# A change to a kernel

A Trainium2 kernel in raw Bass. Each change is traced through the code before it is run; then its result is given, and at the end why.

## The inputs

The reference program's inputs, by name, type and shape:

~~~text
L0_attn_x: float32 [16, 256, 128]
L0_attn_w_qkv: float32 [384, 128]
L0_attn_b_qkv: float32 [384]
L0_attn_w_proj: float32 [128, 128]
L0_attn_b_proj: float32 [128]
L0_attn_pos_independent: float32 [32, 2]
L0_ffn_Wqkv: float32 [6, 128, 3072]
L0_ffn_q_scale: float32 [6, 64]
L0_ffn_k_scale: float32 [6, 64]
L0_ffn_Wo: float32 [6, 1024, 128]
L0_ffn_ln_g: float32 [6, 128]
L0_ffn_ln_b: float32 [6, 128]
L0_ffn_W1: float32 [6, 128, 682]
L0_ffn_b1: float32 [6, 682]
L0_ffn_W2: float32 [6, 341, 128]
L0_ffn_b2: float32 [6, 128]
~~~

## The kernel

This version passes the check below. Parts that the changes do not touch are left out, as marked.

~~~python
from contextlib import ExitStack
import concourse.bass as bass
import numpy as np
from concourse import mybir
F32 = mybir.dt.float32
BF16 = mybir.dt.bfloat16
F32R = mybir.dt.float32r
ALU = mybir.AluOpType
ACT = mybir.ActivationFunctionType
AX = mybir.AxisListType.X
P = 128
B, T, D = 16, 256, 128
TQ = T // P
H = 16
# ... lines 15 to 18 left out
HD = 64
HPC = P // HD
NCH = H // HPC
L = 6
WIN = 32
FI = 341
FC = 3
KB = P + WIN
SPAN = P + KB
# ... lines 28 to 31 left out
SWAP = [(r + 16) % 32 for r in range(32)]
ORDER = [16 * a + r if r < 16 else HD // 2 + 16 * a + r - 16 for a in range(2) for r in range(32)]
C_ID, C_CAUSAL, C_LOCAL, C_COS, C_SIN, C_BLK, C_CEN, C_ONE, C_POS = 0, 128, 512, 800, 1312, 1824, 1952, 2080, 2081
C_N = C_POS + 2 * P
A_Q, A_K, A_V, A_P, A_N = 0, 512, 1024, 1152, 1280
V_BQ, V_BK, V_BV, V_BP, V_POS, V_N = 0, 4, 8, 9, 10, 11
WCH = 2 * P
W_V = NCH * WCH
# ... lines 40 to 46 stand in the diff
F_O = 0
F_1 = F_O + NCH * P
F_G = F_1 + 2 * FC * P
F_B = F_G + 1
F_B1 = F_B + 1
F_2 = F_B1 + 2 * FC
F_B2 = F_2 + FC * P
WF_N = F_B2 + 1
def sequence_kernel(nc, x, consts, toeplitz, hope_w, hope_v, attn_w, ffn_w, out):
    with ExitStack() as ctx:
        def sb(name, shape, dt=F32):
            return ctx.enter_context(nc.sbuf_tensor(name, shape, dt))
        def sem(name):
            return ctx.enter_context(nc.semaphore(name))
        stream = sb("stream", [P, B * T])
# ... lines 62 to 65 left out
        wf = sb("wf", [P, WF_N])
        identb = sb("identb", [P, P], BF16)
        causalb = sb("causalb", [P, S0W], BF16)
        localb = sb("localb", [P, SPAN], BF16)
        mean_w = sb("mean_w", [P, P])
        eps = sb("eps", [P, 1])
        dev = sb("dev", [P, T])
        dsq = sb("dsq", [P, T])
        logv = sb("logv", [P, T])
        rstd = sb("rstd", [P, T])
        xn = sb("xn", [P, T])
        first = ExitStack()
        def sb0(name, shape, dt=F32):
            return first.enter_context(nc.sbuf_tensor(name, shape, dt))
# ... lines 80 to 94 left out
        first.close()
        wh = sb("wh", [P, W_V], F32R)
        wr = sb("wr", [P, W_V], F32R)
        wvh = sb("wvh", [P, NCH * P], F32R)
        wvr = sb("wvr", [P, NCH * P], F32R)
        xh = sb("xh", [P, 2, T], F32R)
        xr = sb("xr", [P, 2, T], F32R)
        cosw = sb("cosw", [P, 2 * T])
        sinw = sb("sinw", [P, 2 * T])
        sq = sb("sq", [P, 2 * T])
# ... lines 105 to 110 left out
        rq = sb("rq", [P, 2, 4])
        nb = sb("nb", [P, 2, 4])
        psum = sb("psum", [P, 2, 4])
        rec = sb("rec", [P, 2, 4])
        pp = sb("pp", [P, 2, HPC, SPAN])
        pt = sb("pt", [P, 2, HPC, TQ, KB])
        vs = sb("vs", [P, TQ, NCH, HPC, HD])
        aot = sb("aot", [P, 2, NCH, T])
        wo = sb("wo", [P, NCH * P])
        w1g = sb("w1g", [P, 2 * FC * P])
        w1h = sb("w1h", [P, 2 * FC * P], F32R)
        w1r = sb("w1r", [P, 2 * FC * P], F32R)
# ... lines 123 to 129 stand in the diff
        fact = sb("fact", [P, FC, T])
        fh = sb("fh", [P, FC, T])
        def bank(name):
            return ctx.enter_context(nc.psum_tensor(name, [P, 512], F32))
        QK, YY, NV, TT, OO, FF = [bank(n) for n in ("QK", "YY", "NV", "TT", "OO", "FF")]
        SS = ctx.enter_context(nc.psum_tensor("SS", [P, 2, 512], F32))
        S0, S1 = SS[:, 0, :], SS[:, 1, :]
        ident = cst[:, C_ID:C_ID + P]
# ... lines 138 to 150 left out
        qk_done = sem("qk_done")
        v_done = sem("v_done")
        s_done = sem("s_done")
        n_done = sem("n_done")
        t_done = sem("t_done")
        pv_done = sem("pv_done")
        y_done = sem("y_done")
        cen_done = sem("cen_done")
        fvar_done = sem("fvar_done")
        b1_done = sem("b1_done")
        w1_done = sem("w1_done")
        w2_done = sem("w2_done")
# ... lines 163 to 178 left out
        qkx_ready = sem("qkx_ready")
        kr_ready = sem("kr_ready")
        rq_ready = sem("rq_ready")
        max_ready = sem("max_ready")
        nb_ready = sem("nb_ready")
        ptp_ready = sem("ptp_ready")
        rec_ready = sem("rec_ready")
        xm_ready = sem("xm_ready")
        xs2_ready = sem("xs2_ready")
        fxn_ready = sem("fxn_ready")
        w1g_ready = sem("w1g_ready")
        b1_ready = sem("b1_ready")
        fval_ready = sem("fval_ready")
        xnew_ready = sem("xnew_ready")
# ... lines 193 to 202 left out
        sq_ready = sem("sq_ready")
# ... lines 204 to 208 left out
        fdsq_ready = sem("fdsq_ready")
        flog_ready = sem("flog_ready")
        frstd_ready = sem("frstd_ready")
        nh_ready = sem("nh_ready")
        w1h_ready = sem("w1h_ready")
        fgate_ready = sem("fgate_ready")
        fact_ready = sem("fact_ready")
# ... lines 216 to 218 left out
        low_ready = sem("low_ready")
        vlow_ready = sem("vlow_ready")
        xr_ready = sem("xr_ready")
        qks_ready = sem("qks_ready")
        qkr_ready = sem("qkr_ready")
        sc_ready = sem("sc_ready")
        nr_ready = sem("nr_ready")
        w1r_ready = sem("w1r_ready")
        fh_ready = sem("fh_ready")
# ... lines 228 to 238 left out
        FIRST = 1
        block = ctx.enter_context(nc.Block())
        def slot(t, n):
            return t[:, bass.ds(n * T, T)]
# ... lines 243 to 251 left out
        def present(p, lag, k0, k1):
            return k0 if p >= lag else k1
        def pipeline(eng, step):
            def sequence(l, s, par, k1, k2, role=None, more=True):
                if role == "first":
                    at = (0, B - 1, B - 2, 1)
                elif role == "second":
                    at = (1, 0, B - 1, 2)
                elif role == "last":
                    at = (B - 1, B - 2, B - 3, 0 if more else None)
                else:
                    at = (s, s - 1, s - 2, s + 1)
                for p in range(NCH):
                    step(l, l * B + s, at, p, True, k1, k2, role, par)
            def middle(l):
                with eng.Fori(1, B // 2 - 1) as h:
                    for par in range(2):
                        sequence(l, 2 * h + par, par, True, True)
                sequence(l, B - 2, 0, True, True)
            sequence(0, 0, 0, False, False, "first")
            sequence(0, 1, 1, True, False, "second")
            with eng.Fori(0, L - 1) as l:
                middle(l)
                sequence(l, B - 1, 1, True, True, "last")
                sequence(l + 1, 0, 0, True, True, "first")
                sequence(l + 1, 1, 1, True, True, "second")
            middle(L - 1)
# ... lines 279 to 285 stand in the diff
            def load_x(g):
                w = B // 4
                return sp.dma_start(stream[:, g * w * T:(g + 1) * w * T].rearrange("p (b t) -> p b t", t=T),
                                    x[g * w:(g + 1) * w].rearrange("b p t -> p b t"))
            load_x(0).then_inc(x0_in, 16)
            sp.dma_start(hv[:, :], hope_v).then_inc(hope_in, 16)
            sp.dma_start(hw[:, :], hope_w).then_inc(hope_in, 16)
# ... lines 293 to 297 left out
            sp.dma_start(wf[:, F_O:F_1], ffn_w[0, :, F_O:F_1]).then_inc(wo_in, 16)
            sp.dma_start(wf[:, F_1:F_2], ffn_w[0, :, F_1:F_2]).then_inc(w1_in, 16)
            sp.dma_start(wf[:, F_2:WF_N], ffn_w[0, :, F_2:WF_N]).then_inc(w2_in, 16)
            for l in range(1, L):
                sp.wait_ge(low_ready, l * NCH + FIRST)
# ... lines 303 to 307 left out
                sp.dma_start(wf[:, F_O:F_1], ffn_w[l, :, F_O:F_1]).then_inc(wo_in, 16)
                sp.wait_ge(w1g_ready, l + FIRST)
                sp.wait_ge(b1_done, l + FIRST)
                sp.wait_ge(b1_ready, l + FIRST)
                sp.dma_start(wf[:, F_1:F_2], ffn_w[l, :, F_1:F_2]).then_inc(w1_in, 16)
                sp.wait_ge(w2_done, l * B + FIRST)
                sp.wait_ge(xnew_ready, l * B + FIRST)
                sp.dma_start(wf[:, F_2:WF_N], ffn_w[l, :, F_2:WF_N]).then_inc(w2_in, 16)
# ... lines 316 to 321 left out
        def _(pe):
            mm = nc.tensor.matmul
            for own in (pos_done, mean_done, var_done, q0_done, k0_done, v0_done, s0_done, t0_done, pv0_done,
                        aot0_done, y0_done, qk_done, v_done, s_done, n_done, pv_done, t_done, y_done,
                        cen_done, fvar_done, b1_done, w1_done, w2_done):
                pe.sem_inc(own, FIRST)
            def mean(src, e):
                pe.wait_ge(log_ready, e + FIRST)
                mm(FF[:, 0:T], mean_w[:, :], src, start=True, stop=True).then_inc(mean_done, 1)
            def variance(e):
                pe.wait_ge(dsq_ready, e + 1 + FIRST)
                mm(FF[:, 0:T], mean_w[:, :], dsq[:, :], start=True, stop=True).then_inc(var_done, 1)
            def q_project(b, r):
                pe.wait_ge(k0_ready, 2 * b + r + FIRST)
                for i in range(2):
                    c = 2 * r + i
                    last = mm(YY[:, i * T:(i + 1) * T], hw[:, A_Q + c * P:A_Q + (c + 1) * P], xn[:, :],
                              start=True, stop=True)
                last.then_inc(q0_done, 1)
            def k_project(b, r):
                pe.wait_ge(q0_ready, 2 * b + r + 1 + FIRST)
                for i in range(2):
                    c = 2 * r + i
                    last = mm(YY[:, i * T:(i + 1) * T], hw[:, A_K + c * P:A_K + (c + 1) * P], xn[:, :],
                              start=True, stop=True)
                last.then_inc(k0_done, 1)
            def prepare():
                pe.wait_ge(setup_ready, 1 + FIRST)
                pe.wait_ge(x0_in, 16)
                mean(slot(stream, 0), 0)
# ... lines 352 to 354 left out
                for c in range(2):
                    last = mm(OO[:, c:c + 1], cst[0:64, C_POS + c * P:C_POS + (c + 1) * P],
# ... lines 357 to 362 left out
            def body(b, prev, nxt):
                def scores0(h):
                    c, s = h // HPC0, STRIP * (h % HPC0)
                    sc = (S0, S1)[h % 2]
# ... lines 367 to 371 left out
                    if h < 8:
# ... lines 373 to 376 left out
                        mm(sc[:, 0:S0W], identr[:, :], tr[:, ts], start=True, stop=False)
                        mm(sc[:, 0:S0W], identr[:, :], th[:, ts], start=False, stop=False)
                    else:
                        mm(sc[:, 0:S0W], identb[:, :], causalb[:, :], start=True, stop=False)
                    mm(sc[:, 0:P], qh[s:s + STRIP, c, 0:P], kh[s:s + STRIP, c, 0:P], start=False, stop=False)
                    mm(sc[:, P:S0W], qh[s:s + STRIP, c, P:T], kh[s:s + STRIP, c, :],
                       start=False, stop=True).then_inc(s0_done, 1)
                for h in range(H):
# ... lines 385 to 389 left out
                    if h == SLOT_V:
                        if prev:
                            pe.wait_ge(aot0_ready, b - 1 + FIRST)
                        for t in range(TQ):
                            last = mm(NV[:, t * P:(t + 1) * P], xn[:, t * P:(t + 1) * P], hw[:, A_V:A_V + P],
# ... lines 395 to 405 left out
                    if prev and h == SLOT_MEAN2:
                        pe.wait_ge(x1_ready, b + FIRST)
                        mean(slot(skip, b - 1), 2 * b)
                    if prev and h == SLOT_VAR2:
                        variance(2 * b)
                    if nxt and h == SLOT_MEAN1:
                        if not prev:
                            pe.wait_ge(x_in, 48)
                        mean(slot(stream, b + 1), 2 * b + 1)
# ... lines 415 to 421 left out
            def transposes0(b, h, prev):
                tb = (TT, QK)[h % 2]
# ... lines 424 to 429 left out
            def values0(b, h):
# ... lines 431 to 436 left out
                mm(o[:, 0, hh, :], pt0[:, h % 2, 0:P], v0[:, 0, hh, :], start=True, stop=True)
                mm(o[:, 1, hh, :], pt0[:, h % 2, P:2 * P], v0[:, 0, hh, :], start=True, stop=False)
                mm(o[:, 1, hh, :], pt0[:, h % 2, 2 * P:3 * P], v0[:, 1, hh, :], start=False, stop=True)\
# ... lines 440 to 445 left out
            def project(b, e):
                pe.wait_ge(log_ready, e + FIRST)
                pe.wait_ge(aot0_ready, b + 1 + FIRST)
                mm(FF[:, 0:T], hw[:, A_P:A_P + P], aot0[:, :], start=True, stop=True).then_inc(y0_done, 1)
            def finish():
                transposes0(B, -1, True)
                values0(B, -2)
                values0(B, -1)
                output(B - 1)
                project(B - 1, 2 * B - 1)
                pe.wait_ge(x1_ready, B + FIRST)
                mean(slot(skip, B - 1), 2 * B - 1)
                variance(2 * B - 1)
# ... lines 459 to 464 stand in the diff
                    pe.wait_ge(kr_ready, G - 1 + FIRST)
                    for sc in (S0, S1):
                        mm(sc[:, 0:SPAN], identb[:, :], localb[:, :], start=True, stop=False)
                    for i, sc in enumerate((S0, S1)):
                        f = HD * i
                        mm(sc[:, 0:P], qkr[f:f + HD, par, 0:P], kr[f:f + HD, par, 0:P], start=False, stop=False)
                    for i, sc in enumerate((S0, S1)):
                        f = HD * i
# ... lines 473 to 492 stand in the diff
                    if k0 and p in LATER:
                        pe.wait_ge(v_ready, 4 * n + LATER[p] + FIRST)
                    elif p == 0:
                        pe.wait_ge(v_ready, 4 * n + FIRST)
                    for i in range(HPC):
                        for t in range(TQ):
                            k, at_key = TQ * i + t, KB * t
# ... lines 500 to 506 stand in the diff
                                  start=(j == 0), stop=(j == FC - 1))
                    last.then_inc(w2_done, 1)
                if k2 and p < 3:
# ... lines 510 to 519 stand in the diff
                    if role == "first":
                        pe.wait_ge(vlow_ready, l * 2 + h + 1 + FIRST)
                    if present(p, 4, k0, k1):
                        pe.wait_ge(pt_ready, G - 3 + FIRST)
                    pe.wait_ge(v_ready, 4 * n + g + FIRST)
                    ts, ws = slice(t * P, (t + 1) * P), slice(h * VH, (h + 1) * VH)
                    mm(TT[:, :], xh[:, odd, ts], wvr[:, ws], start=True, stop=False)
                    mm(TT[:, :], xr[:, odd, ts], wvh[:, ws], start=False, stop=False)
                    mm(TT[:, :], xh[:, odd, ts], wvh[:, ws], start=False, stop=True).then_inc(v_done, 1)
                if present(p, 5, k0, k1):
                    c = (p - 5) % NCH
                    pe.wait_ge(aot_ready, G - 4 + FIRST)
                    if c == 0:
                        if role == "first":
                            pe.wait_ge(wo_ready, l + 1 + FIRST)
                        if k1:
                            pe.wait_ge(xs2_ready, n + FIRST)
                    last = mm(YY[:, 0:T], wo[:, c * P:(c + 1) * P], aot[:, odd if p >= 5 else 1 - odd, c, :],
                              start=(c == 0), stop=(c == NCH - 1))
                    if c == NCH - 1:
                        last.then_inc(y_done, 1)
                if present(p, 4, k0, k1):
                    par, c = p % 2, (p - 4) % NCH
                    pe.wait_ge(pt_ready, G - 3 + FIRST)
                    pe.wait_ge(ptp_ready, G - 3 + FIRST)
# ... lines 545 to 549 left out
                    for i in range(HPC):
                        mm(OO[i * HD:(i + 1) * HD, 0:KB], vs[:, 0, c, i, :], pt[:, par, i, 0, :],
                           start=True, stop=False, skip_group_check=True)
                    for i in range(HPC):
                        last = mm(OO[i * HD:(i + 1) * HD, P:T], vs[:, 1, c, i, :], pt[:, par, i, 1, 0:P],
                                  start=False, stop=True, skip_group_check=True)
                    last.then_inc(pv_done, 1)
                if role == "second" and p == 6:
                    pe.wait_ge(w1_in, l * 16 + 16)
                    pe.wait_ge(rq_ready, G + FIRST)
                    for c in range(2 * FC):
                        last = mm(NV[:, B1_AT + c:B1_AT + c + 1], wf[:, F_1 + c * P:F_1 + (c + 1) * P],
                                  wf[:, F_B:F_B + 1], start=True, stop=True)
                    last.then_inc(b1_done, 1)
# ... lines 564 to 569 stand in the diff
                                  start=True, stop=True)
                    last.then_inc(n_done, 1)
                if role == "second" and p == 7:
                    pe.wait_ge(w1r_ready, l + 1 + FIRST)
                    pe.wait_ge(w2_in, l * 16 + 16)
            def up(m, j):
                pe.wait_ge(nr_ready, m + 1 + FIRST)
                if j:
                    pe.wait_ge(fval_ready, m * FC + j + FIRST)
                for i in range(2):
                    c = (2 * j + i) * P
                    o = FF[:, i * T:(i + 1) * T]
                    mm(o, w1r[:, c:c + P], nh[:, :], start=True, stop=False)
                    mm(o, w1h[:, c:c + P], nr[:, :], start=False, stop=False)
                    last = mm(o, w1h[:, c:c + P], nh[:, :], start=False, stop=True)
                last.then_inc(w1_done, 1)
            pipeline(pe, step)
        @block.vector
        def _(dve):
            v = nc.vector
            for own in (setup_ready, casts_ready, hbias_ready, dev_ready, ln_ready, k0_ready, v0_ready,
                        max0_ready, pt0_ready, rec0_ready, ao0_ready, x1_ready, tables_ready, clear_ready, v_ready,
                        qkc_ready, qkx_ready, kr_ready, rq_ready, max_ready, nb_ready, ptp_ready, rec_ready,
                        xm_ready, xs2_ready, fxn_ready, w1g_ready, b1_ready, fval_ready, xnew_ready, total_ready):
                dve.sem_inc(own, FIRST)
            def centre(src, e):
                dve.wait_ge(mean_done, e + 1 + FIRST)
                dve.wait_ge(ln_ready, e + FIRST)
                v.tensor_tensor(dev[:, :], src, FF[:, 0:T], ALU.subtract).then_inc(dev_ready, 1)
            def scale(dst, e):
                dve.wait_ge(rstd_ready, e + 1 + FIRST)
                v.tensor_tensor(dst, dev[:, :], rstd[:, :], ALU.mult).then_inc(ln_ready, 1)
            v.memset(mean_w[:, :], 1.0 / D)
            v.memset(eps[:, :], EPS)
            v.memset(v0[:, :, :, :], 1.0)
            v.memset(xs2[:, :], 0.0).then_inc(setup_ready, 1)
            dve.wait_ge(setup_ready, 1 + FIRST)
            centre(slot(stream, 0), 0)
            scale(xn[:, :], 0)
# ... lines 609 to 611 left out
            v.tensor_copy(localb[:, :], cst[:, C_LOCAL:C_LOCAL + SPAN]).then_inc(casts_ready, 1)
            v.tensor_copy(identr[:, :], ident).then_inc(casts_ready, 1)
            dve.wait_ge(hope_in, 32)
            v.tensor_scalar(hbias[:, 0:4], hv[:, V_BQ:V_BQ + 4], HD0 ** -0.5, cst[:, C_ONE:C_ONE + 1],
                            ALU.mult, ALU.add)
            v.tensor_copy(hbias[:, 4:6], hv[:, V_BK:V_BK + 2])
            dve.wait_ge(pos_done, 1 + FIRST)
            v.tensor_tensor(hbias[:, 6:8], OO[:, 0:2], hv[:, V_BK + 2:V_BK + 4], ALU.add).then_inc(hbias_ready, 1)
            dve.wait_ge(hbias_ready, 1 + FIRST)
            def k_evac(b, r):
                dve.wait_ge(k0_done, 2 * b + r + 1 + FIRST)
                for i in range(2):
                    c = 2 * r + i
                    last = v.tensor_scalar(kh[:, c, :], YY[:, i * T:(i + 1) * T], hbias[:, 4 + c:5 + c], None, ALU.add)
# ... lines 626 to 628 left out
            def body(b, prev, nxt):
                for h in range(H):
                    sc = (S0, S1)[h % 2]
                    dve.wait_ge(s0_done, b * H + h + 1 + FIRST)
                    v.tensor_reduce(nmax0[:, h, 0:1], sc[:, 0:P], AX, ALU.max, negate=True)
                    v.tensor_reduce(nmax0[:, h, 1:2], sc[:, P:S0W], AX, ALU.max, negate=True)\
# ... lines 635 to 647 left out
                    if prev and h == SLOT_MEAN2:
                        centre(slot(skip, b - 1), 2 * b)
                    if prev and h == SLOT_VAR2 + 1:
                        scale(slot(stream, b - 1), 2 * b)
                    if nxt and h == SLOT_MEAN1:
                        centre(slot(stream, b + 1), 2 * b + 1)
                    if nxt and h == SLOT_VAR1 + 1:
                        scale(xn[:, :], 2 * b + 1)
                    if nxt and h == SLOT_K0:
                        k_evac(b + 1, 0)
            def pt_evac(b, h, prev):
# ... lines 659 to 661 left out
                v.tensor_copy(pt0[:, h % 2, :], (TT, QK)[h % 2][:, 0:S0W]).then_inc(pt0_ready, 1)
            def normalise(b):
# ... lines 664 to 668 left out
                v.tensor_tensor(ao0[:, :, :].rearrange("p t (h e) -> p (t h) e", e=HD0), o[:, :, 0:HD0],
                                rec0[:, :].unsqueeze(2).to_broadcast([P, TQ * H, HD0]), ALU.mult)\
                    .then_inc(ao0_ready, 1)
            def add_x(b):
                dve.wait_ge(y0_done, b + 1 + FIRST)
                v.scalar_tensor_tensor(slot(skip, b), FF[:, 0:T], hv[:, V_BP:V_BP + 1], slot(stream, b),
                                       ALU.add, ALU.add).then_inc(x1_ready, 1)
            def finish():
# ... lines 677 to 679 left out
                centre(slot(skip, B - 1), 2 * B - 1)
                scale(slot(stream, B - 1), 2 * B - 1)
            attention0(dve, prepare, body, finish)
            def step(l, n, at, p, k0, k1, k2, role, odd):
                G = n * NCH + p
                if role == "first" and p == 0:
                    dve.wait_ge(wa_in, l * 16 + 16)
                    for i in range(2):
                        last = v.tensor_scalar(cosw[:, i * T:(i + 1) * T], cst[:, C_COS + i * T:C_COS + (i + 1) * T],
                                               wa[:, W_SC + 2 * i:W_SC + 2 * i + 1], None, ALU.mult)
                    last.then_inc(tables_ready, 1)
                    dve.wait_ge(tables_ready, l + 1 + FIRST)
                if present(p, 3, k0, k1):
                    dve.wait_ge(p_ready, G - 2 + FIRST)
# ... lines 694 to 711 stand in the diff
                        dve.wait_ge(qkr_ready, G - 1 + FIRST)
# ... lines 713 to 718 stand in the diff
                    dve.wait_ge(qkr_ready, G + FIRST)
                    if present(p, 3, k0, k1):
                        dve.wait_ge(s_done, G - 2 + FIRST)
                        dve.wait_ge(p_ready, G - 2 + FIRST)
                    v.scalar_tensor_tensor(kr[:, par, :], NV[:, 0:T], NORM_MAX, qkr[:, par, T:2 * T],
                                           ALU.min, ALU.mult).then_inc(kr_ready, 1)
                    v.tensor_scalar(rq[:, par, :], NV[:, T:T + 4], NORM_MAX, None, ALU.min).then_inc(rq_ready, 1)
                if role == "second" and p == 7:
# ... lines 727 to 752 stand in the diff
                    dve.wait_ge(v_done, 4 * n + g + 1 + FIRST)
                    if k1:
                        dve.wait_ge(pv_done, (n - 1) * NCH + 4 * (h + 1) + FIRST)
                    v.tensor_copy(vs[:, t, 4 * h:4 * (h + 1), :, :].rearrange("p c i e -> p (c i e)"), TT[:, :])\
                        .then_inc(v_ready, 1)
                if role == "second" and p == 5:
                    dve.wait_ge(w1_in, l * 16 + 16)
                    dve.wait_ge(w1r_ready, l + FIRST)
                    v.tensor_scalar(w1g[:, :], wf[:, F_1:F_G], wf[:, F_G:F_G + 1], None, ALU.mult)\
                        .then_inc(w1g_ready, 1)
                if role == "second" and p == 7:
                    dve.wait_ge(w2_in, l * 16 + 16)
            def value(m, j):
                dve.wait_ge(fgate_ready, m * FC + j + 1 + FIRST)
                if j == 0:
                    dve.wait_ge(fh_ready, m + FIRST)
                v.tensor_scalar(fval[:, j, :], FF[:, 0:T], b1g[:, 2 * j:2 * j + 1], None, ALU.add)\
                    .then_inc(fval_ready, 1)
            dve.wait_ge(ln_ready, 2 * B + FIRST)
            v.memset(xh[:, :, :].bitcast(F32), 0.0)
            v.memset(xr[:, :, :].bitcast(F32), 0.0)
            v.memset(pt[:, :, :, 0, P:KB], 0.0).then_inc(clear_ready, 1)
            dve.wait_ge(clear_ready, 1 + FIRST)
            pipeline(dve, step)
            dve.wait_ge(xnew_ready, L * B + FIRST)
            for g in range(4):
                w = B * T // 4
                v.tensor_tensor(skip[:, g * w:(g + 1) * w], stream[:, g * w:(g + 1) * w], skip[:, g * w:(g + 1) * w],
                                ALU.add)\
                    .then_inc(total_ready, 1)
        @block.scalar
        def _(act):
            a = nc.scalar.activation
            for own in (dsq_ready, log_ready, rstd_ready, q0_ready, p0_ready, aot0_ready, high_ready, vhigh_ready,
                        xh_ready, sq_ready, log2_ready, rn_ready, p_ready, pt_ready, aot_ready, fdsq_ready,
                        flog_ready, frstd_ready, nh_ready, w1h_ready, fgate_ready, fact_ready, wo_ready):
                act.sem_inc(own, FIRST)
            nc.scalar.preload_act_table_set("natural_log_exp_and_others")
            act.wait_ge(setup_ready, 1 + FIRST)
            def squares(e):
                act.wait_ge(dev_ready, e + 1 + FIRST)
                a(dsq[:, :], dev[:, :], ACT.Square).then_inc(dsq_ready, 1)
            def deviation(e):
                act.wait_ge(var_done, e + 1 + FIRST)
                a(logv[:, :], FF[:, 0:T], ACT.Ln, bias=eps[:, 0:1]).then_inc(log_ready, 1)
                act.wait_ge(log_ready, e + 1 + FIRST)
                a(rstd[:, :], logv[:, :], ACT.Exp, scale=-0.5).then_inc(rstd_ready, 1)
            def q_evac(b, r):
                act.wait_ge(q0_done, 2 * b + r + 1 + FIRST)
                for i in range(2):
                    c = 2 * r + i
                    last = a(qh[:, c, :], YY[:, i * T:(i + 1) * T], ACT.Identity, bias=hbias[:, c:c + 1],
# ... lines 805 to 811 left out
            def body(b, prev, nxt):
                for h in range(H):
                    sc = (S0, S1)[h % 2]
# ... lines 815 to 841 left out
            def split(k, c):
                ws = slice(c * WCH, (c + 1) * WCH)
                a(wh[:, ws], wa[:, ws], ACT.Copy).then_inc(high_ready, 1)
            def vsplit(k, h):
                ws = slice(h * VH, (h + 1) * VH)
                a(wvh[:, ws], wa[:, W_V + h * VH:W_V + (h + 1) * VH], ACT.Copy).then_inc(vhigh_ready, 1)
            def shift(m, par, src):
                a(xh[0:HD, par, :], src[0:HD, :], ACT.Copy)
                a(xh[HD:P, par, 1:T], src[HD:P, 0:T - 1], ACT.Copy).then_inc(xh_ready, 1)
            def step(l, n, at, p, k0, k1, k2, role, odd):
                G = n * NCH + p
                if present(p, 1, k0, k1):
                    act.wait_ge(n_done, G + FIRST)
                    act.wait_ge(rn_ready, G - 1 + FIRST)
# ... lines 856 to 861 stand in the diff
                        act.wait_ge(pv_done, G - 5 + FIRST)
                    a(pt[:, p % 2, :, :, 0:P], TT[:, :].rearrange("p (i t q) -> p i t q", i=HPC, t=TQ), ACT.Copy)\
                        .then_inc(pt_ready, 1)
                if k1 and p == 7:
                    act.wait_ge(fvar_done, n + FIRST)
# ... lines 867 to 891 stand in the diff
                    if present(p, 4, k0, k1):
                        act.wait_ge(t_done, G - 3 + FIRST)
                        act.wait_ge(ptp_ready, G - 3 + FIRST)
                        act.wait_ge(rec_ready, G - 3 + FIRST)
                    for i in range(HPC):
                        for t, (lo, hi) in enumerate(((0, P), (P, SPAN))):
                            k = HPC * t + i
# ... lines 899 to 904 stand in the diff
                    if k1:
                        act.wait_ge(qk_done, n * NCH + FIRST)
                        act.wait_ge(v_done, 4 * n + FIRST)
                    shift(n + 1, 1 - odd, slot(stream, at[3]))
                if role == "first" and not k1 and p + 1 < NCH:
                    split(p + 1, p + 1)
                if role == "last" and at[3] is not None:
                    if p == 0:
                        act.wait_ge(wa_in, l * 16 + 32)
                    act.wait_ge(qk_done, G + 1 + FIRST)
                    split((l + 1) * NCH + p, p)
# ... lines 916 to 918 left out
                if role == "first" and p == 4:
                    act.wait_ge(wo_in, l * 16 + 16)
                    if k1:
                        act.wait_ge(y_done, n + FIRST)
                    a(wo[:, :], wf[:, F_O:F_1], ACT.Copy).then_inc(wo_ready, 1)
                if role == "second" and p == 5:
                    act.wait_ge(w1g_ready, l + 1 + FIRST)
                    act.wait_ge(w1_done, (n - 1) * FC + FIRST)
                    a(w1h[:, :], w1g[:, :], ACT.Copy).then_inc(w1h_ready, 1)
                if role == "second" and p == 7:
                    act.wait_ge(b1_ready, l + 1 + FIRST)
                if present(p, 4, k0, k1):
                    c = (p - 4) % NCH
                    act.wait_ge(pv_done, G - 3 + FIRST)
# ... lines 933 to 938 stand in the diff
                    act.wait_ge(fact_ready, m + FIRST)
                a(fgate[:, j, :], FF[:, T:2 * T], ACT.Identity, bias=b1g[:, 2 * j + 1:2 * j + 2])\
                    .then_inc(fgate_ready, 1)
            act.wait_ge(clear_ready, 1 + FIRST)
            act.wait_ge(wa_in, 16)
            split(0, 0)
            vsplit(0, 0)
            vsplit(1, 1)
            shift(0, 0, slot(stream, 0))
            pipeline(act, step)
        @block.gpsimd
        def _(pool):
            g = nc.gpsimd
            for own in (high0_ready, bias0_ready, low_ready, vlow_ready, xr_ready, qks_ready, qkr_ready, sc_ready,
                        nr_ready, w1r_ready, fh_ready, sinw_ready):
                pool.sem_inc(own, FIRST)
            def split(k, c):
                ws = slice(c * WCH, (c + 1) * WCH)
                pool.wait_ge(high_ready, k + 1 + FIRST)
                g.tensor_tensor(wr[:, ws], wa[:, ws], wh[:, ws], ALU.subtract).then_inc(low_ready, 1)
            def vsplit(k, h):
                ws = slice(h * VH, (h + 1) * VH)
                pool.wait_ge(vhigh_ready, k + 1 + FIRST)
                g.tensor_tensor(wvr[:, ws], wa[:, W_V + h * VH:W_V + (h + 1) * VH], wvh[:, ws], ALU.subtract)\
                    .then_inc(vlow_ready, 1)
            def shift(m, par, src):
                pool.wait_ge(xh_ready, m + 1 + FIRST)
                g.tensor_tensor(xr[0:HD, par, :], src[0:HD, :], xh[0:HD, par, :], ALU.subtract).then_inc(xr_ready, 1)
                pool.wait_ge(xr_ready, 2 * m + 1 + FIRST)
                g.tensor_tensor(xr[HD:P, par, 1:T], src[HD:P, 0:T - 1], xh[HD:P, par, 1:T], ALU.subtract)\
                    .then_inc(xr_ready, 1)
                pool.wait_ge(xr_ready, 2 * m + 2 + FIRST)
            def step(l, n, at, p, k0, k1, k2, role, odd):
                G = n * NCH + p
                if role == "first" and p == 0:
                    pool.wait_ge(wa_in, l * 16 + 16)
                    for i in range(2):
                        last = g.tensor_tensor(sinw[:, i * T:(i + 1) * T], cst[:, C_SIN + i * T:C_SIN + (i + 1) * T],
# ... lines 977 to 982 stand in the diff
                    pool.wait_ge(qkx_ready, G + 1 + FIRST)
                    g.tensor_tensor(qks[:, p % 2, :], qkx[:, p % 2, :], sinw[:, :], ALU.mult).then_inc(qks_ready, 1)
                if present(p, 3, k0, k1):
                    par = (p - 3) % 2
                    for i in range(HPC):
                        for t, (lo, hi) in enumerate(((0, P), (P, SPAN))):
                            k = HPC * t + i
                            last = g.tensor_scalar(pp[:, par, i, lo:hi], pp[:, par, i, lo:hi], rec[:, par, k:k + 1], 1.0,
                                                   ALU.mult, ALU.mult)
                    last.then_inc(sc_ready, 1)
                if k0:
                    par = p % 2
                    pool.wait_ge(qks_ready, G + 1 + FIRST)
                    if p >= 2 or k1:
# ... lines 997 to 1010 stand in the diff
                    split(p + 1, p + 1)
                if role == "last" and at[3] is not None:
                    split((l + 1) * NCH + p, p)
                    if p in (3, 7):
                        vsplit((l + 1) * 2 + p // 4, p // 4)
                if role == "second" and p == 5:
                    pool.wait_ge(w1h_ready, l + 1 + FIRST)
                    g.tensor_tensor(w1r[:, :], w1g[:, :], w1h[:, :], ALU.subtract).then_inc(w1r_ready, 1)
            pool.wait_ge(toep_in, 16)
            for h in range(8):
# ... lines 1021 to 1023 left out
                g.tensor_tensor(tr[:, ts], toep[:, ts], th[:, ts], ALU.subtract).then_inc(bias0_ready, 1)
# ... lines 1025 to 1028 left out
            shift(0, 0, slot(stream, 0))
            pipeline(pool, step)
def constants():
# ... lines 1032 to 1038 left out
    d1 = i + WIN - np.arange(KB)[None]
    m0, m1 = (np.where((d >= 0) & (d <= WIN), 0.0, MASKED) for d in (d0, d1))
    c[:, C_LOCAL:C_LOCAL + SPAN] = np.concatenate([m0, m1], 1)
    c[:, C_CEN:C_CEN + P] = np.eye(P) - 1.0 / D
    half = np.arange(0, HD, 2, dtype=np.float32)
    inv_freq = (np.float32(1.0) / np.float32(10000.0) ** (half / np.float32(HD))).astype(np.float32)
# ... lines 1045 to 1047 left out
    base = ((half + np.float32(0.4 * HD)) / np.float32(1.4 * HD)).astype(np.float32)
    scale = base[None].astype(np.float64) ** ((t - T // 2) / np.float32(WIN // 2))[:, None].astype(np.float64)
    scale = np.concatenate([scale, scale], 1)
    cos, sin = np.cos(fr.astype(np.float64)), np.sin(fr.astype(np.float64))
    sign = np.where(np.arange(HD) < HD // 2, -1.0, 1.0)[None]
    for k, sc in enumerate((8.0 * scale, 1.0 / scale)):
        at = C_COS + k * T
        c[:, at:at + T] = np.tile((cos * sc).T[ORDER], (2, 1))
        at = C_SIN + k * T
        c[:, at:at + T] = np.tile((sin * sign * sc).T[ORDER], (2, 1))
    c[:, C_BLK:C_BLK + P] = np.kron(np.eye(2), np.ones((HD, HD)))
# ... lines 1059 to 1076 left out
def kernel(**inputs):
# ... lines 1078 to 1087 left out
    for at, bt, k in ((A_Q, V_BQ, 0), (A_K, V_BK, 1)):
        w = np.zeros((NC0, HPC0, STRIP, D), f)
        w[:, :, :HD0] = wqkv[k]
        hope_w[:, at:at + NC0 * P] = w.reshape(NC0 * P, D).T
# ... lines 1092 to 1100 left out
    partner = (order + HD // 2) % HD
# ... lines 1102 to 1106 left out
    for i, (nm, at) in enumerate((("q", order), ("q", partner), ("k", order), ("k", partner))):
# ... lines 1108 to 1116 left out
    for j in range(FC):
        e = min(P, FI - j * P)
        for i in range(2):
            at = i * FI + j * P
# ... lines 1121 to 1139 left out
~~~

## The check

Each version is built for the chip and then run in the instruction-level simulator with its race detector on. The run must end, and the outputs must be finite and agree with the reference within bounds. A version can fail by a data race, a semaphore race, a deadlock, NaN or inf, wrong values, a read of memory that it has not written, or a refusal by the build. The simulator fills memory that was never written with NaN and refuses most reads of bytes that still belong to an earlier tile.

## Change 1, to the kernel above

~~~diff
--- before.py
+++ after.py
@@ -40,7 +40,7 @@
 W_SC = W_V + NCH * P
 WA_N = W_SC + 4
 VH = NCH * P // 2
-VSTEP = (0, 3, 5, 7)
+VSTEP = (2, 3, 4, 7)
 LATER = {p + 1: g + 1 for g, p in enumerate(VSTEP[:-1])}
 B1_AT = 2 * P + 16
 NM_AT = SPAN + 32
@@ -123,7 +123,7 @@
         b1g = sb("b1g", [P, 2 * FC])
         nh = sb("nh", [P, T], F32R)
         nr = sb("nr", [P, T], F32R)
-        xm = sb("xm", [P, T])
+        xm = sb("xm", [P, 2, T])
         xs2 = sb("xs2", [P, T])
         fval = sb("fval", [P, FC, T])
         fgate = sb("fgate", [P, FC, T])
@@ -279,7 +279,7 @@
             sequence(L - 1, B - 1, 1, True, True, "last", more=False)
             for p in range(NCH):
                 step(L - 1, L * B, (None, B - 1, B - 2, None), p, False, True, True, None, 0)
-            for p in range(6):
+            for p in range(7):
                 step(L - 1, L * B + 1, (None, None, B - 1, None), p, False, False, True, None, 1)
         @block.sync
         def _(sp):
@@ -459,6 +459,20 @@
             attention0(pe, prepare, body, finish)
             def step(l, n, at, p, k0, k1, k2, role, odd):
                 G = n * NCH + p
+                if k0:
+                    w, qk = p * WCH, QK
+                    if role == "first":
+                        pe.wait_ge(low_ready, l * NCH + p + 1 + FIRST)
+                    if p == 0:
+                        pe.wait_ge(xr_ready, 2 * n + 2 + FIRST)
+                    pe.wait_ge(sq_ready, G + FIRST)
+                    for i in range(2):
+                        c = w + i * P
+                        o = qk[:, i * T:(i + 1) * T]
+                        mm(o, wr[:, c:c + P], xh[:, odd, :], start=True, stop=False)
+                        mm(o, wh[:, c:c + P], xr[:, odd, :], start=False, stop=False)
+                        last = mm(o, wh[:, c:c + P], xh[:, odd, :], start=False, stop=True)
+                    last.then_inc(qk_done, 1)
                 if present(p, 2, k0, k1):
                     par = p % 2
                     pe.wait_ge(p_ready, G - 2 + FIRST)
@@ -473,20 +487,9 @@
                         last = mm(sc[:, P:SPAN], qkr[f:f + HD, par, P:T], kr[f:f + HD, par, P - WIN:T],
                                   start=False, stop=True)
                     last.then_inc(s_done, 1)
-                if k0:
-                    w, qk = p * WCH, QK
-                    if role == "first":
-                        pe.wait_ge(low_ready, l * NCH + p + 1 + FIRST)
-                    if p == 0:
-                        pe.wait_ge(xr_ready, 2 * n + 2 + FIRST)
-                    pe.wait_ge(sq_ready, G + FIRST)
-                    for i in range(2):
-                        c = w + i * P
-                        o = qk[:, i * T:(i + 1) * T]
-                        mm(o, wr[:, c:c + P], xh[:, odd, :], start=True, stop=False)
-                        mm(o, wh[:, c:c + P], xr[:, odd, :], start=False, stop=False)
-                        last = mm(o, wh[:, c:c + P], xh[:, odd, :], start=False, stop=True)
-                    last.then_inc(qk_done, 1)
+                if k1 and p == 7:
+                    pe.wait_ge(fdsq_ready, n + FIRST)
+                    mm(FF[:, T:2 * T], mean_w[:, :], dsq[:, :], start=True, stop=True).then_inc(fvar_done, 1)
                 if present(p, 4, k0, k1):
                     pe.wait_ge(sc_ready, G - 3 + FIRST)
                     pe.wait_ge(pt_ready, G - 4 + FIRST)
@@ -500,7 +503,7 @@
                             last = nc.tensor.transpose(TT[:, k * P:(k + 1) * P],
                                                        pp[:, p % 2, i, at_key:at_key + P], ident)
                     last.then_inc(t_done, 1)
-                if k2 and p == 4:
+                if k2 and p == 5:
                     pe.wait_ge(fh_ready, n - 1 + FIRST)
                     for j in range(FC):
                         last = mm(FF[:, 0:T], wf[:, F_2 + j * P:F_2 + (j + 1) * P], fh[:, j, :],
@@ -510,10 +513,8 @@
                     up(n - 2, p)
                 if k1 and p == 6:
                     pe.wait_ge(xs2_ready, n + FIRST)
+                    pe.wait_ge(xnew_ready, n - 1 + FIRST)
                     mm(FF[:, 0:T], cen, xs2[:, :], start=True, stop=True).then_inc(cen_done, 1)
-                if k1 and p == 7:
-                    pe.wait_ge(fdsq_ready, n + FIRST)
-                    mm(FF[:, T:2 * T], mean_w[:, :], dsq[:, :], start=True, stop=True).then_inc(fvar_done, 1)
                 if k0 and p in VSTEP:
                     g = VSTEP.index(p)
                     h, t = g // TQ, g % TQ
@@ -564,6 +565,8 @@
                 if k0:
                     pe.wait_ge(sq_ready, G + 1 + FIRST)
                     pe.wait_ge(rq_ready, G + FIRST)
+                    if role == "second" and p == 7:
+                        pe.wait_ge(b1_ready, l + 1 + FIRST)
                     mm(NV[:, 0:T], blk, sq[:, T:2 * T], start=True, stop=True)
                     for t in range(TQ):
                         last = mm(NV[:, T + 2 * t:T + 2 * t + 2], sq[:, t * P:(t + 1) * P], cst[:, C_BLK:C_BLK + P:HD],
@@ -694,18 +697,20 @@
                     if present(p, 5, k0, k1):
                         dve.wait_ge(sc_ready, G - 4 + FIRST)
                     v.reciprocal(rec[:, (p - 3) % 2, :], psum[:, (p - 3) % 2, :]).then_inc(rec_ready, 1)
-                if k2 and p == 5:
+                if present(p, 4, k0, k1):
+                    dve.wait_ge(sc_ready, G - 3 + FIRST)
+                    if present(p, 6, k0, k1):
+                        dve.wait_ge(pv_done, G - 5 + FIRST)
+                    v.transpose(pt[P - WIN:P, p % 2, :, 0, P:KB], pp[0:WIN, p % 2, :, P:KB]).then_inc(ptp_ready, 1)
+                if k2 and 1 <= p <= 3:
+                    value(n - 2, p - 1)
+                if k2 and p == 0:
+                    dve.wait_ge(frstd_ready, n - 1 + FIRST)
+                    v.tensor_tensor(xn[:, :], FF[:, 0:T], rstd[:, :], ALU.mult).then_inc(fxn_ready, 1)
+                if k2 and p == 6:
                     dve.wait_ge(w2_done, n - 1 + FIRST)
-                    v.scalar_tensor_tensor(slot(stream, at[2]), FF[:, 0:T], wf[:, F_B2:F_B2 + 1], xm[:, :],
+                    v.scalar_tensor_tensor(slot(stream, at[2]), FF[:, 0:T], wf[:, F_B2:F_B2 + 1], xm[:, odd, :],
                                            ALU.add, ALU.add).then_inc(xnew_ready, 1)
-                if k1 and p == 5:
-                    dve.wait_ge(y_done, n + FIRST)
-                    dve.wait_ge(xnew_ready, n - 1 + FIRST)
-                    x = slot(stream, at[1])
-                    v.tensor_tensor(xm[:, :], YY[:, 0:T], x, ALU.add).then_inc(xm_ready, 1)
-                    v.tensor_tensor(xs2[0:HD, :], YY[0:HD, 0:T], x[0:HD, :], ALU.add)
-                    v.tensor_tensor(xs2[HD:P, 1:T], YY[HD:P, 0:T - 1], x[HD:P, 0:T - 1], ALU.add)\
-                        .then_inc(xs2_ready, 1)
                 if k0:
                     dve.wait_ge(qk_done, G + 1 + FIRST)
                     if p >= 2 or k1:
@@ -713,6 +718,16 @@
                     qk = QK
                     v.tensor_tensor(qkc[:, p % 2, :], qk[:, :], cosw[:, :], ALU.mult).then_inc(qkc_ready, 1)
                     v.stream_shuffle(qkx[:, p % 2, :], qk[:, :], SWAP).then_inc(qkx_ready, 1)
+                if present(p, 2, k0, k1):
+                    par = p % 2
+                    dve.wait_ge(s_done, G - 1 + FIRST)
+                    dve.wait_ge(nb_ready, G - 2 + FIRST)
+                    nm = S0[:, NM_AT:NM_AT + 4]
+                    v.tensor_reduce(nm[:, 0:2], SS[:, :, 0:P], AX, ALU.max, negate=True)
+                    v.tensor_reduce(nm[:, 2:4], SS[:, :, P:SPAN], AX, ALU.max, negate=True).then_inc(max_ready, 1)
+                    dve.wait_ge(max_ready, G - 1 + FIRST)
+                    dve.wait_ge(rq_ready, G - 1 + FIRST)
+                    v.tensor_tensor(nb[:, par, :], nm, rq[:, par, :], ALU.mult).then_inc(nb_ready, 1)
                 if present(p, 1, k0, k1):
                     par = (p - 1) % 2
                     dve.wait_ge(rn_ready, G + FIRST)
@@ -727,26 +742,13 @@
                     dve.wait_ge(b1_done, l + 1 + FIRST)
                     v.tensor_tensor(b1g[:, :], NV[:, B1_AT:B1_AT + 2 * FC], wf[:, F_B1:F_B1 + 2 * FC], ALU.add)\
                         .then_inc(b1_ready, 1)
-                if present(p, 4, k0, k1):
-                    dve.wait_ge(sc_ready, G - 3 + FIRST)
-                    if present(p, 6, k0, k1):
-                        dve.wait_ge(pv_done, G - 5 + FIRST)
-                    v.transpose(pt[P - WIN:P, p % 2, :, 0, P:KB], pp[0:WIN, p % 2, :, P:KB]).then_inc(ptp_ready, 1)
-                if k2 and 1 <= p <= 3:
-                    value(n - 2, p - 1)
-                if k2 and p == 0:
-                    dve.wait_ge(frstd_ready, n - 1 + FIRST)
-                    v.tensor_tensor(xn[:, :], FF[:, 0:T], rstd[:, :], ALU.mult).then_inc(fxn_ready, 1)
-                if present(p, 2, k0, k1):
-                    par = p % 2
-                    dve.wait_ge(s_done, G - 1 + FIRST)
-                    dve.wait_ge(nb_ready, G - 2 + FIRST)
-                    nm = S0[:, NM_AT:NM_AT + 4]
-                    v.tensor_reduce(nm[:, 0:2], SS[:, :, 0:P], AX, ALU.max, negate=True)
-                    v.tensor_reduce(nm[:, 2:4], SS[:, :, P:SPAN], AX, ALU.max, negate=True).then_inc(max_ready, 1)
-                    dve.wait_ge(max_ready, G - 1 + FIRST)
-                    dve.wait_ge(rq_ready, G - 1 + FIRST)
-                    v.tensor_tensor(nb[:, par, :], nm, rq[:, par, :], ALU.mult).then_inc(nb_ready, 1)
+                if k1 and p == 5:
+                    dve.wait_ge(y_done, n + FIRST)
+                    x = slot(stream, at[1])
+                    v.tensor_tensor(xm[:, 1 - odd, :], YY[:, 0:T], x, ALU.add).then_inc(xm_ready, 1)
+                    v.tensor_tensor(xs2[0:HD, :], YY[0:HD, 0:T], x[0:HD, :], ALU.add)
+                    v.tensor_tensor(xs2[HD:P, 1:T], YY[HD:P, 0:T - 1], x[HD:P, 0:T - 1], ALU.add)\
+                        .then_inc(xs2_ready, 1)
                 if k0 and p in VSTEP:
                     g = VSTEP.index(p)
                     h, t = g // TQ, g % TQ
@@ -856,6 +858,14 @@
                     a(lg[:, :], NV[:, 0:T + 4], ACT.Ln).then_inc(log2_ready, 1)
                     act.wait_ge(log2_ready, G + FIRST)
                     a(NV[:, 0:T + 4], lg[:, :], ACT.Exp, scale=-0.5).then_inc(rn_ready, 1)
+                if k2 and p == 0:
+                    act.wait_ge(fxn_ready, n - 1 + FIRST)
+                    act.wait_ge(w1_done, (n - 2) * FC + FIRST)
+                    a(nh[:, :], xn[:, :], ACT.Copy).then_inc(nh_ready, 1)
+                if k0:
+                    act.wait_ge(qkx_ready, G + 1 + FIRST)
+                    act.wait_ge(n_done, G + FIRST)
+                    a(sq[:, :], QK[:, :], ACT.Square).then_inc(sq_ready, 1)
                 if present(p, 4, k0, k1):
                     act.wait_ge(t_done, G - 3 + FIRST)
                     if present(p, 6, k0, k1):
@@ -867,25 +877,6 @@
                     a(logv[:, :], FF[:, T:2 * T], ACT.Ln, bias=eps[:, 0:1]).then_inc(flog_ready, 1)
                     act.wait_ge(flog_ready, n + FIRST)
                     a(rstd[:, :], logv[:, :], ACT.Exp, scale=-0.5).then_inc(frstd_ready, 1)
-                if k2 and p == 3:
-                    nc.scalar.preload_act_table_set("gelu_and_others")
-                if k0:
-                    act.wait_ge(qkx_ready, G + 1 + FIRST)
-                    act.wait_ge(n_done, G + FIRST)
-                    a(sq[:, :], QK[:, :], ACT.Square).then_inc(sq_ready, 1)
-                if k2 and p == 3:
-                    act.wait_ge(fgate_ready, (n - 1) * FC + FIRST)
-                    act.wait_ge(fh_ready, n - 2 + FIRST)
-                    a(fact[:, :, :], fgate[:, :, :], ACT.Gelu).then_inc(fact_ready, 1)
-                if k2 and p == 3:
-                    nc.scalar.preload_act_table_set("natural_log_exp_and_others")
-                if k1 and p == 6:
-                    act.wait_ge(cen_done, n + FIRST)
-                    a(dsq[:, :], FF[:, 0:T], ACT.Square).then_inc(fdsq_ready, 1)
-                if k2 and p == 0:
-                    act.wait_ge(fxn_ready, n - 1 + FIRST)
-                    act.wait_ge(w1_done, (n - 2) * FC + FIRST)
-                    a(nh[:, :], xn[:, :], ACT.Copy).then_inc(nh_ready, 1)
                 if present(p, 2, k0, k1):
                     par = p % 2
                     act.wait_ge(nb_ready, G - 1 + FIRST)
@@ -899,6 +890,9 @@
                             last = a(pp[:, par, i, lo:hi], SS[:, i, lo:hi], ACT.Exp, bias=nb[:, par, k:k + 1],
                                      scale=rq[:, par, k:k + 1], accum_out=psum[:, par, k:k + 1])
                     last.then_inc(p_ready, 1)
+                if k1 and p == 6:
+                    act.wait_ge(cen_done, n + FIRST)
+                    a(dsq[:, :], FF[:, 0:T], ACT.Square).then_inc(fdsq_ready, 1)
                 if k2 and p < 3:
                     gate(n - 2, p)
                 if p == 6 and k0 and at[3] is not None:
@@ -933,6 +927,14 @@
                     if c == 0 and k1:
                         act.wait_ge(y_done, n - 1 + FIRST)
                     a(aot[:, odd if p >= 4 else 1 - odd, c, :], OO[:, 0:T], ACT.Copy).then_inc(aot_ready, 1)
+                if k2 and p == 3:
+                    nc.scalar.preload_act_table_set("gelu_and_others")
+                if k2 and p == 3:
+                    act.wait_ge(fgate_ready, (n - 1) * FC + FIRST)
+                    act.wait_ge(fh_ready, n - 2 + FIRST)
+                    a(fact[:, :, :], fgate[:, :, :], ACT.Gelu).then_inc(fact_ready, 1)
+                if k2 and p == 3:
+                    nc.scalar.preload_act_table_set("natural_log_exp_and_others")
             def gate(m, j):
                 act.wait_ge(w1_done, m * FC + j + 1 + FIRST)
                 if j == 0:
@@ -977,6 +979,14 @@
                                                wa[:, W_SC + 2 * i + 1:W_SC + 2 * i + 2].to_broadcast([P, T]), ALU.mult)
                     last.then_inc(sinw_ready, 1)
                     pool.wait_ge(sinw_ready, l + 1 + FIRST)
+                if k2 and p == 0:
+                    pool.wait_ge(nh_ready, n - 1 + FIRST)
+                    g.tensor_tensor(nr[:, :], xn[:, :], nh[:, :], ALU.subtract).then_inc(nr_ready, 1)
+                if k2 and p == 4:
+                    pool.wait_ge(fact_ready, n - 1 + FIRST)
+                    pool.wait_ge(fval_ready, (n - 1) * FC + FIRST)
+                    pool.wait_ge(w2_done, n - 2 + FIRST)
+                    g.tensor_tensor(fh[:, :, :], fval[:, :, :], fact[:, :, :], ALU.mult).then_inc(fh_ready, 1)
                 if present(p, 3, k0, k1):
                     pool.wait_ge(rec_ready, G - 2 + FIRST)
                 if k0:
@@ -997,14 +1007,6 @@
                         pool.wait_ge(s_done, G - 1 + FIRST)
                         pool.wait_ge(kr_ready, G - 1 + FIRST)
                     g.tensor_tensor(qkr[:, par, :], qkc[:, par, :], qks[:, par, :], ALU.add).then_inc(qkr_ready, 1)
-                if k2 and p == 0:
-                    pool.wait_ge(nh_ready, n - 1 + FIRST)
-                    g.tensor_tensor(nr[:, :], xn[:, :], nh[:, :], ALU.subtract).then_inc(nr_ready, 1)
-                if k2 and p == 3:
-                    pool.wait_ge(fact_ready, n - 1 + FIRST)
-                    pool.wait_ge(fval_ready, (n - 1) * FC + FIRST)
-                    pool.wait_ge(w2_done, n - 2 + FIRST)
-                    g.tensor_tensor(fh[:, :, :], fval[:, :, :], fact[:, :, :], ALU.mult).then_inc(fh_ready, 1)
                 if p == 6 and k0 and at[3] is not None:
                     shift(n + 1, 1 - odd, slot(stream, at[3]))
                 if role == "first" and not k1 and p + 1 < NCH:
~~~

### Trace

1. The hunks, in order.
- `VSTEP` goes from (0,3,5,7) to (2,3,4,7), so `LATER` becomes {3:1, 4:2, 5:3}. This touches TT, `vs`, `v_done` and `v_ready`.
- `xm` becomes `[P, 2, T]`. The tail loop becomes `range(7)`.
- PE: the QK block precedes scores. `fvar` at p=7 moves before the transposes. The `w2` matmul goes from p=4 to p=5. `cen` gains `xnew_ready, n - 1`. A `b1_ready` wait precedes the p=7 norms. Banks: QK, SS, FF, NV.
- DVE: the pt transpose, `value` and `xn` come first. `xnew` moves to p=6. Max/nb precedes kr/rq. `xm`/`xs2` come after kr and lose the `xnew_ready` wait.
- ACT: `nh` and `sq` come before the pt copy, `dsq` follows the exps, and gelu goes to the end of p=3.
- Pool: `nr` moves to the top, and `fh` goes to p=4 at the top.

2. Does the TT rotation still hold? In sequence n, `v` g=0,1,2,3 is issued at p=2,3,4,7.
- Transposes at p=3 wait `v_ready` 4n+1, at p=4 4n+2, and at p=5 4n+3. At p=0 of the next sequence they wait 4(n+1), which is g=3 of p=7. In n=0, p=2 and 3 have no transposes, because `present(p,4)` is k1=False.
- Each `v` also waits `v_ready, 4 * n + g + FIRST`. Where transposes ran it waits `pt_ready, G - 3`, so ACT has finished reading TT. At n=0, p=4 that is `pt_ready` 1, produced by ACT at p=4. Closed.

3. Is `vs` written before its reads and after the old ones? Head pair c=0 is read at p=4 and needs g=0,1 (p=2,3). c=4 is read at p=0 of n+1 and needs g=2,3 (p=4,7).
- Overwrite of h=0 waits `pv_done` (n-1)*8+4, met in sequence n-1 at p=7.
- Overwrite of h=1 at p=4 waits (n-1)*8+8, which is the PV of c=7 at step n, p=3. PE issues that one step earlier, so p=4 is the earliest step at which this wait needs nothing from its own step.
- The `vs` wait before PV may be in the omitted lines 545 to 549. The step order puts its producers at least one step ahead.

4. Does a weight split overtake `v`? Pool's split of h=0 for the next layer is at p=3, and h=1 is at p=7, in the "last" sequence. g=1 remains at p=3 and g=3 at p=7, so the last reader of each half has not moved. The ACT guards are in omitted lines 916 to 918. Any wait satisfiable before on g=1 at p=3 is still satisfiable.

5. FF timeline for step n with k2.
- p=0: `xn` waits `frstd_ready` n-1 (ACT, step n-1, p=7). `nh`, then `nr`, then `up(0)` follow, each behind its semaphore.
- p=0..2: up and gate. p=1..3: value. `up(j)` waits `fval_ready` m*3+j, given by `value(j-1)` at DVE p=j. That waits gate j-1 at ACT p=j-1. No loop.
- p=3: gelu waits `fgate_ready` (n-1)*3. Its set is loaded before it and the log/exp set after it. Only Ln and Exp after it need the second. p=4: `fh` waits `fact_ready` n-1, `fval_ready` and `w2_done` n-2.
- p=5: `w2` waits `fh_ready` n-1, hence every gate and value read of FF is over. p=6: `xnew` waits `w2_done` n-1. `cen` waits `xnew_ready` n-1 before writing FF[:,0:T]. Without that wait PE would overwrite FF while DVE reads it, so the new line closes it.
- `dsq` waits `cen_done` n, and `fvar` waits `fdsq_ready` n and writes only columns T:2T. The Trainium skill's PSUM page says a starting matmul clears written bits of the bank, not data, so the centred values survive to `xn`. n=1: `xnew_ready` 0+FIRST is already met.

6. `xm` halves: step n writes `xm[:, 1 - odd, :]` for item n-1, and step n+1 reads `xm[:, odd, :]`, the same half since parity flips. Across a layer boundary the parities run 1, 0, 1. The tail uses 0 and 1. The half written at n, p=5 was last read at n-1, p=6.
- Is that ordered without the removed wait? `cen` of step n-1 waits `xnew_ready` n-2, and DVE then waits `y_done` n, from a later PE matmul. The PSUM page states matmuls complete in program order. Closed.
- The RAW on `xm` passes through `xs2_ready`, `cen` and later `w2_done`. DVE is a strict FIFO, and the `xs2` increment is two instructions later. The `stream` slot read as `x` was rewritten some 15 steps earlier, covered by the same `cen` chain.

7. Can the late `xm` at p=5 deadlock YY? PE's c=0 projection at p=5 waits `xs2_ready` n. DVE first needs `qk_done` G+1 and `s_done` G-1 (both earlier in PE's step), `rn_ready` G (from `n_done` G of PE step G-1), `qkr_ready` G of Pool's previous step, and `y_done` n from PE p=4. None comes from PE's PV or norms of p=5. PE's p=5 `w2` also precedes it and needs only Pool p=4. Closed.

8. QK before scores: QK waits `sq_ready` G, with DVE's reads inside it, since `sq` waits `qkx_ready`. Scores wait `p_ready` G-2 and `kr_ready` G-1, both of step G-1. ACT `sq` ahead of the pt copy waits `qkx_ready` G+1, and DVE reaches that after `xnew` at p=6, whose `w2` was issued at p=5. PE's later wait on `pt_ready` G-3 therefore has no cycle. `nh` ahead of `sq` needs `xn`, which DVE now issues before qkx.

9. Max/nb ahead of kr: nb reads the rq of item G-2, waiting `rq_ready` G-1 from the previous step. kr then writes the other parity, whose reader, exp of G-3, is covered by `p_ready` G-2. The overwritten nb half was read by exp of G-4, also covered by the reciprocal's `p_ready` wait. The early pt transpose waits `sc_ready` G-3 and `pv_done` G-5, both past steps.

10. NV at "second", p=7: b1 columns 272 to 277 do not meet norm columns 0 to 259. The new `b1_ready` wait keeps PE off the bank while DVE reads it. DVE reaches `b1g` after kr, which needs nothing PE issues later in p=7. SP: `w2_done` and `xnew_ready` reach l*B at p=5 and 6 of "second", before PE and DVE wait `w2_in` at p=7. No cycle.

11. Tail: step LB+1 runs p=0..6. `w2` falls at p=5 and `xnew` at p=6, giving `xnew_ready` L*B for the final wait. `range(6)` would have hung. The new `xm` slices stay legal [P, T] SBUF operands; growth is 1 KiB per partition.

12. Weighing: no open fault. The riskiest new access is `cen` writing FF[:,0:T] in the same step as `xnew` reads it, closed by `pe.wait_ge(xnew_ready, n - 1 + FIRST)`. Next is the unguarded-looking `xm` overwrite, closed by halves and the `cen` chain. Residual risk sits in the omitted waits. The forecast is a pass.

Verdict before the run: it passes the check (chance of passing: 88 in 100).

### Result

The version passed the check. It also gave the right result on a Trainium2 chip.

## Why change 1 passed

A near version failed with a data race:

~~~text
PsumBankConflict: PSUM bank conflict (core 0): PE WRITE(NV) and the earlier DVE READ(NV) both use PSUM bank 2, partitions 0-31, and nothing orders them: the earlier instruction is DVE instruction #1117 and engine PE is only synchronized with DVE instructions through #1116.
Prior Instruction I-6458 : DVE TensorTensor wait:S[b1_done]>=2 out=[dt.float32@b1g_set:[[6, 128], [1, 6]]] in=[dt.float32@NV_set+272:[[512, 128], [1, 6]], dt.float32@wf_set+1794:[[2185, 128], [1, 6]]] op=AluOpType.add  update:S[b1_ready]++1
[cut]
~~~

From that version to this one:

~~~diff
--- before.py
+++ after.py
@@ -566,4 +566,6 @@
                     pe.wait_ge(sq_ready, G + 1 + FIRST)
                     pe.wait_ge(rq_ready, G + FIRST)
+                    if role == "second" and p == 7:
+                        pe.wait_ge(b1_ready, l + 1 + FIRST)
                     mm(NV[:, 0:T], blk, sq[:, T:2 * T], start=True, stop=True)
                     for t in range(TQ):
~~~

The easiest place to break is bank NV in the "second" sequence at p=7. DVE reads `NV[:, B1_AT:B1_AT + 2 * FC]` (columns 272 to 277) into `b1g`, and PE then starts the norm matmuls into `NV[:, 0:T]`. The columns are disjoint but the bank is shared. The Trainium skill's PSUM page says two engines collide by bank and quadrant, not by address.

In the kernel before the change, the `ptp_ready` transpose stood after the `b1g` read on DVE. PE's wait on `ptp_ready, G - 3 + FIRST`, before its norms, therefore covered the read. The change moves that transpose to the front, so its increment no longer covers `b1g`. The remaining wait, `rq_ready, G + FIRST`, is met by the instruction just before `b1g`.

The near version shows this: PE is synchronized through DVE #1116, while the read is #1117, I-6458. That #1116 is the `rq` instruction is likely, from the code order; the message names only #1117. The added `pe.wait_ge(b1_ready, l + 1 + FIRST)` waits on the increment carried by the read itself. It makes no cycle, since DVE's `b1g` needs `b1_done` from p=6 and nothing that PE issues later in p=7. The bank rule comes from the message and the PSUM page, and the missing order from the code.

The trace in hindsight. The forecast was right. Step 10 decided it: it puts the b1 columns at 272 to 277 and the norms at 0 to 259, and names `b1_ready` as what keeps PE off the bank. It does not say that the moved `ptp_ready` transpose had given this order before. Step 12 ranks the `cen` write and the `xm` halves above this place; both are closed by the code, and a version without the `cen` wait was not run. Step 3 leaves a doubt on lines 545 to 549, though the printed `v_ready` wait of the p=4 transposes (4n+2) already precedes that PV. Step 4 rests partly on lines 916 to 918. The pass in the simulator and the right result on the chip leave no failure from either.

To carry over. When an instruction with a semaphore increment is moved ahead of others on its engine, list the accesses that used to stand before that increment. For each PSUM bank among them, find another wait that covers the access, even where the columns are disjoint.
